# A change to a kernel

A Trainium2 kernel in raw Bass. Each change is traced through the code before it is run; then its result is given, and at the end why.

## The inputs

From the reference program:

~~~python
kernel_name = 'mk_gnn_resnorm_d4_gnn_r32_5cd20b'
~~~

The reference program's inputs, by name, type and shape:

~~~text
x: float32 [3125, 64]
src: int32 [103125]
dst: int32 [103125]
edge_attr_3: float32 [103125, 3]
edge_attr_32: float32 [103125, 32]
L0_gnn_W1: float32 [64, 64]
L0_gnn_a_src1: float32 [4, 16]
L0_gnn_a_dst1: float32 [4, 16]
L0_gnn_b1: float32 [64]
L0_gnn_W2: float32 [64, 64]
L0_gnn_a_src2: float32 [1, 64]
L0_gnn_a_dst2: float32 [1, 64]
L0_gnn_b2: float32 [64]
L1_gnn_q1_w: float32 [64, 64]
L1_gnn_q1_b: float32 [64]
L1_gnn_k1_w: float32 [64, 64]
L1_gnn_k1_b: float32 [64]
L1_gnn_v1_w: float32 [64, 64]
L1_gnn_v1_b: float32 [64]
L1_gnn_e1_w: float32 [32, 64]
L1_gnn_s1_w: float32 [64, 64]
L1_gnn_s1_b: float32 [64]
L1_gnn_q2_w: float32 [64, 64]
L1_gnn_q2_b: float32 [64]
L1_gnn_k2_w: float32 [64, 64]
L1_gnn_k2_b: float32 [64]
L1_gnn_v2_w: float32 [64, 64]
L1_gnn_v2_b: float32 [64]
L1_gnn_e2_w: float32 [32, 64]
L1_gnn_s2_w: float32 [64, 64]
L1_gnn_s2_b: float32 [64]
L1_gnn_skip_w: float32 [128, 64]
L1_gnn_skip_b: float32 [64]
L2_gnn_Wd1: float32 [3, 64]
L2_gnn_bd1: float32 [64]
L2_gnn_g1: float32 [64]
L2_gnn_b1: float32 [64]
L2_gnn_Wd2: float32 [64, 64]
L2_gnn_bd2: float32 [64]
L2_gnn_g2: float32 [64]
L2_gnn_b2: float32 [64]
L2_gnn_W1: float32 [64, 64]
L2_gnn_W2: float32 [64, 64]
L2_gnn_W3: float32 [64, 64]
~~~

## The kernel

This version passes the check below. Parts that the changes do not touch are left out, as marked.

~~~python
import numpy as np
import concourse.bass as bass
from concourse import mybir
from contextlib import ExitStack
N, E, D = 3125, 103125, 64
NP, NT = 125, 25
T = 128
J = 4
W = J * T
G = 102
U = 3
B = 6
assert B % U == 0 and G % B == 0
S = G * W
EP = 2 * S
TILES = EP // T
# ... lines 17 to 21 left out
PARTS = [(0, 9), (9, 8), (17, 8)]
P = len(PARTS)
KINDS = ["gat1", "gat2", "tc1", "tc2", "pt", "gc1", "gc2"]
CI, CB, CM, CN = 0, 128, 256, 320
CE, CO = CN + NT, CN + NT + 128
CW = CO + 128
def shape_constants():
    c = np.zeros((128, CW), np.float32)
    c[:, CI:CI + 128] = np.eye(128)
    c[:64, CB:CB + 64] = 1
    c[64:, CB + 64:CB + 128] = 1
    for k in range(2):
        c[k::2, CE + 128 * k:CE + 128 * k + 128] = np.eye(128)[k::2]
    f = np.arange(64)
    c[:64, CM:CM + 64] = f[:, None] // 16 == f[None, :] // 16
    c[:NP, CN:CN + NT] = np.arange(N).reshape(NP, NT)
    return c
def build(nc, a):
    f32, bf16, i32 = mybir.dt.float32, mybir.dt.bfloat16, mybir.dt.int32
    ALU, ACT, AX = mybir.AluOpType, mybir.ActivationFunctionType, mybir.AxisListType.X
    ds = bass.ds
    on_axis0 = lambda ap: bass.IndirectOffsetOnAxis(ap=ap, axis=0)
    ctx = ExitStack()
    def sb(name, shape, dt=f32):
        return ctx.enter_context(nc.sbuf_tensor(name, shape, dt))
    def dram(name, shape, dt=f32):
        return nc.dram_tensor(name, shape, dt, kind="Internal").ap()
    sems = {}
    def sem(name):
        if name not in sems:
            sems[name] = ctx.enter_context(nc.semaphore(name))
        return sems[name]
    def need(eng, name, value):
        if not isinstance(value, int) or value > 0:
            eng.wait_ge(sem(name), value)
    with ctx:
        table = dram("table", [N, 128])
        table3 = dram("table3", [N, 64])
        spread = dram("spread", [EP, 64])
        flags = dram("flags", [G, 2, 2 * W], bf16)
        ends = dram("ends", [EP, 128])
# ... lines 63 to 68 stand in the diff
        hmask, nid = cst[0:64, CM:CM + 64], cst[0:NP, CN:CN + NT]
        even, odd = cst[:, CE:CE + 128], cst[:, CO:CO + 128]
        X = sb("X", [NP, NT, D])
        H = sb("H", [NP, NT, D])
        scratch = [sb(f"scratch{i}", [128, NT, D]) for i in range(3)]
        tmp, SK = [t[0:NP] for t in scratch[0:2]], scratch[2][0:NP]
        TT = sb("TT", [128, NT, 256])
        R = sb("R", [NP, NT, 128])
        R3 = R[:, :, 0:64]
        xT = sb("xT", [65, NT, NP])
        h1T = sb("h1T", [65, NT, NP])
        starts = sb("starts", [NP, NT])
        endsn = sb("endsn", [NP, NT])
        has = sb("has", [NP, NT])
# ... lines 83 to 90 stand in the diff
        crossb = sb("crossb", [64, 1])
        wc = {"gat1": sb("wc_gat1", [65, 192]), "gat2": sb("wc_gat2", [65, 192]),
              "tc1": sb("wc_tc1", [65, 256]), "tc2": sb("wc_tc2", [65, 256]), "pt": sb("wc_pt", [65, 192])}
        wT = sb("wT", [64, 2, 64])
        avec = sb("avec", [64, 4])
        amat = sb("amat", [64, 2, 192])
        skw = sb("skw", [65, 2, 64])
        we = [sb(f"we{i}", [64, 128]) for i in range(2)]
        bias = sb("bias", [NP, 2, 64])
        wd1 = sb("wd1", [7, 128])
        wd2 = sb("wd2", [128, 128])
        pv4 = sb("pv4", [128, 6])
        mcol = sb("mcol", [128, 2])
        epsc = sb("epsc", [128, 1])
        Gt = [sb(f"Gt{i}", [128, J, 2, 128]) for i in range(U)]
        ix = [sb(f"ix{i}", [128, 2 * J], i32) for i in range(U)]
        xd = [sb(f"xd{i}", [128, J, 2, 64]) for i in range(U)]
        fl = [sb(f"fl{i}", [128, 2 * W], bf16) for i in range(U)]
        ea = [sb(f"ea{i}", [128, W]) for i in range(U)]
        ex = [sb(f"ex{i}", [128, W]) for i in range(U)]
        sr = sb("sr", [128, W])
        sl = sb("sl", [128, W])
        M = [sb(f"M{i}", [128, W + 1]) for i in range(U)]
        arg = sb("arg", [128, 2 * W])
        ap = sb("ap", [128, 2 * W])
        pv = sb("pv", [128, W])
        num = [sb(f"num{i}", [128, W]) for i in range(U)]
        den = [sb(f"den{i}", [128, W]) for i in range(U)]
        O = [sb(f"O{i}", [128, 2, J, 128]) for i in range(U)]
        O3 = [o[:, :, :, 0:64] for o in O]
        mg = sb("mg", [128, 3])
        mgb = sb("mgb", [64, 3])
        mw = sb("mw", [64, 6])
        parity = sb("parity", [64, 2])
        ps = [ctx.enter_context(nc.psum_tensor(f"ps{i}", [128, 512], f32)) for i in range(8)]
        pX, pS, pV, pR, pN, pD = ps[0], ps[1], ps[2:5], ps[5], ps[6], ps[7]
        flat = lambda t: t.rearrange("p t c -> p (t c)")
        bc = lambda t: t.unsqueeze(2).to_broadcast([NP, t.shape[1], 64])
# ... lines 129 to 141 left out
        K = 2 * J
# ... lines 143 to 150 left out
        first = parts(scratch[2])
# ... lines 152 to 160 left out
        def mlp_before(kind, it, m):
            m = m // 2 if m < LAG else G - U + LATE.index(m) if m in LATE else m - U
            return G * order(kind) + B * it + m
# ... lines 164 to 167 left out
        def mlp_lap(kind, it, b):
            return MG // U * order(kind) + it + b // U
        def batch_before(kind, it, i):
            return BATCHES * order(kind) + B // U * it + i
# ... lines 172 to 175 left out
        def mlp_load(sp, kind, it, c):
            b = c // 2
            q = b % U
            if b >= U or order(kind) > 0:
                sp.wait_ge(sem("mlp_products"), mlp_done(kind, it, c - 2 * U))
            g = MG * order(kind) + B // 2 * it + b
            sp.dma_start(mx[q][0:6, :], a["ea3"][ds(g, 1), :, :].rearrange("a p j -> p (a j)")) \
                .then_inc(sem(f"mlp_in{q}"), 16)
        def mlp_product(pe, kind, it, m):
            b = mlp_group(it, m)
            if m % 2:
                pe.wait_ge(sem("mlp_gelus"), mlp_done(kind, it, m - LAG))
                w, x = wd2[:, :], first[b % U]
# ... lines 189 to 191 left out
            need(pe, "mlp_kept", mlp_before(kind, it, m))
            pe.matmul(mu[:, :], w, x, start=True, stop=True).then_inc(sem("mlp_products"), 1)
        def mlp_keep(act, kind, it, m):
# ... lines 195 to 201 left out
            need(act, "mlp_variances", mlp_before(kind, it, m))
            act.activation(msq[:, :], u, ACT.Square).then_inc(sem("mlp_squared"), 1)
        def mlp_variance(pe, kind, it, m):
            i, column = batch_columns(m)
            pe.wait_ge(sem("mlp_squared"), mlp_done(kind, it, m))
            need(pe, "mlp_logged", batch_before(kind, it, i))
            need(pe, "mlp_roots_kept", batch_before(kind, it, i) - (m < G and m % U == 0))
            for j in range(J):
# ... lines 210 to 212 left out
        def batch_logs(act, kind, it, i):
            n = batch_before(kind, it, i)
            act.wait_ge(sem("mlp_variances"), mlp_done(kind, it, batch_layers(it, i)[-1]))
            need(act, "mlp_roots_turned", n)
# ... lines 217 to 220 left out
        def batch_turn(pe, kind, it, i):
            n = batch_before(kind, it, i)
            pe.wait_ge(sem("mlp_rooted"), n + 1)
            need(pe, "mlp_roots_kept", n)
            pe.transpose(rootT, root[:, :], ident).then_inc(sem("mlp_roots_turned"), 1)
        def batch_keep(dve, kind, it, i):
            dve.wait_ge(sem("mlp_roots_turned"), batch_before(kind, it, i) + 1)
            need(dve, "mlp_spread", mlp_before(kind, it, batch_layers(it, i)[0]))
            dve.tensor_copy(roots[:, :], rootT).then_inc(sem("mlp_roots_kept"), 1)
        def mlp_spread(pe, kind, it, m, product):
            i, row = batch_columns(m)
            pe.wait_ge(sem("mlp_roots_kept"), batch_before(kind, it, i) + 1)
            pe.wait_ge(sem("mlp_kept"), mlp_done(kind, it, product))
            need(pe, "mlp_scaled", mlp_before(kind, it, m))
            for j in range(J):
                r = row + 2 * j
# ... lines 237 to 243 left out
        def mlp_gelus(act, kind, it, i):
            layers = batch_layers(it, i)
            for m in layers:
                b, k = mlp_group(it, m), m % 2
                act.wait_ge(sem("mlp_scaled"), mlp_done(kind, it, m))
                if k and (b >= U or order(kind) > 0):
                    act.wait_ge(sem(f"mlp_stored{b % U}"), 16 * mlp_lap(kind, it, b))
                act.activation((second if k else first)[b % U], ring[m % (2 * U)], ACT.Gelu,
                               scale=pv4[:, 3 * k:3 * k + 1], bias=pv4[:, 1 + 3 * k:2 + 3 * k]) \
                    .then_inc(sem("mlp_gelus"), 1)
            for m in layers:
                if m % 2:
                    b = mlp_group(it, m)
                    act.wait_ge(sem("mlp_gelus"), mlp_done(kind, it, m))
                    act.dma_start(dist[ds(MG * order(kind) + B // 2 * it + b, 1), :, :]
                                  .rearrange("a p j -> p (a j)"), second[b % U]) \
                        .then_inc(sem(f"mlp_stored{b % U}"), 16)
        def spread_at(it, c, place):
            m = c - 5 if c % U == 2 and place == 0 else c - 4 if c % U == 2 or (c % U == 0 and place == 0) else -1
# ... lines 263 to 267 left out
        def mlp_step_pe(pe, kind, it, c, place):
            if place == 1 and c > 0 and mlp_here(it, c - 1):
                mlp_variance(pe, kind, it, c - 1)
            if spread_at(it, c, place) is not None:
                mlp_spread(pe, kind, it, spread_at(it, c, place), last_layer(it, c - 1))
            if place == 1 and mlp_here(it, c):
# ... lines 274 to 286 left out
        def mlp_step_dve(dve, kind, it, c, place):
            if c % U == 2 and c > U and place == 0:
                batch_keep(dve, kind, it, c // U - 1)
            m = c - 5 if (c % U, place) in ((0, 0), (2, 1)) else c - 4 if (c % U, place) == (0, 1) else -1
# ... lines 291 to 317 left out
        def mlp_tail_dve(dve, kind):
            full = G // U - 1
            mlp_scale(dve, kind, 0, G - U - 1)
            for i in (full, full + 1):
                batch_keep(dve, kind, 0, i)
                for m in batch_layers(0, i):
                    mlp_scale(dve, kind, 0, m)
            for q in range(U):
                dve.wait_ge(sem(f"mlp_stored{q}"), 16 * (MG // U) * (order(kind) + 1))
        def order(kind):
            return KINDS.index(kind)
        def base(kind):
            return G * (int(kind[-1]) - 1) if kind.startswith("gc") else G * order(kind)
        def count(kind, it, c):
            return base(kind) + B * it + c + 1
        def lap(it, c):
            return B // U * it + c // U
        def head(kind):
            return 2 * B if kind in MLP_IN else B
        def rows_merged(kind):
            return sum(1 if k.startswith("gc") else 2 for k in KINDS[:order(kind) + 1])
        def nload(kind):
            return 2 if kind.startswith("gc") else 4 if kind.startswith("gat") else 5
        def loads_before(kind):
            return 16 * (G // U) * sum(nload(k) for k in KINDS[:order(kind)])
        def uses(kind, it, c):
            return (G // U) * order(kind) + lap(it, c)
        def walk(eng, step, head=B):
            for c in range(head):
                step(0, c, c == 0, False)
            with eng.Fori(0, (G - B - head) // B) as it:
                for c in range(head, head + B):
                    step(it, c, False, False)
            for c in range(G - B, G):
# ... lines 352 to 368 stand in the diff
                    for h in range(2):
                        sp.dma_start(fl[s][64 * h:64 * h + 64, 0:W],
                                     flags[ds(g, 1), h, 0:W].to_broadcast([64, W])).then_inc(loaded, 16)
                    return
                need(sp, "shifted", n - U)
                need(sp, "values_turned", n - U)
                for h in range(2):
                    sp.dma_start(fl[s][64 * h:64 * h + 64, :], flags[ds(g, 1), h, :].to_broadcast([64, 2 * W])) \
                        .then_inc(loaded, 16)
                sv = spread.rearrange("(c g j p) f -> c g p j f", c=2, g=G, j=J)
                for h in range(2):
                    sp.dma_start(xd[s][:, :, h, :], sv[h, ds(g, 1)].rearrange("a p j f -> p (a j) f")) \
                        .then_inc(loaded, 16)
                if kind in ("tc1", "tc2"):
                    sp.dma_start(ea[s][0:64, :], a["ea32"][ds(g, 1), :, :].rearrange("a p j -> p (a j)")) \
                        .then_inc(loaded, 16)
                if kind == "pt":
                    sp.dma_start(ea[s][:, :], dist[ds(g, 1), :, :].rearrange("a p j -> p (a j)")) \
                        .then_inc(loaded, 16)
            walk(sp, step, head(kind))
        def pass_pool(pool, kind):
            gc = kind.startswith("gc")
            pool.wait_ge(sem("tables_written"), 16 * P * (order(kind) + 1))
            def step(it, c, first, last):
                s = c % U
                pool.wait_ge(sem(f"indices{s}"), 16 * (uses(kind, it, c) + 1))
                need(pool, "gc_turned" if gc else "values_turned", count(kind, it, c) - U)
                if not isinstance(it, int):
                    pool.nop(nofuse=True)
                for h in range(2):
                    for j in range(J):
                        k = h * J + j
                        src = table3 if gc else table
                        to = Gt[s][:, j, 0, 64 * h:64 * h + 64] if gc else Gt[s][:, j, h, :]
# ... lines 403 to 408 stand in the diff
            edge = None if gat else ident if kind == "pt" else we[int(kind == "tc2")]
            ek = 128 if kind == "pt" else 64
            VS = 2 if gat else U
            def turn(out, s, half, signal):
                if edge is not None:
                    pe.matmul(out[:, :], edge[0:ek, :], ea[s][0:ek, :], start=True, stop=False)
                for j in range(J):
                    rows = Gt[s][:, j, :, :].rearrange("p c f -> p (c f)")[:, half:256:2]
                    cols = out[:, T * j:T * j + T]
                    if edge is None:
                        last = pe.transpose(cols, rows, ident)
                    else:
                        last = pe.matmul(cols, rows, ident, start=False, stop=(j == J - 1))
                last.then_inc(sem(signal), 1)
            def turn_targets(it, c):
                s = c % U
                n = count(kind, it, c)
                pe.wait_ge(sem(f"loaded{s}"), loads_before(kind) + 16 * nload(kind) * (lap(it, c) + 1))
                need(pe, "spread_out", n - 1)
                for j in range(J):
                    last = pe.transpose(pX[:, T * j:T * j + T],
                                        xd[s][:, j, :, :].rearrange("p c f -> p (c f)"), ident)
                last.then_inc(sem("targets_turned"), 1)
            def turn_sources(it, c):
                s = c % U
                n = count(kind, it, c)
                pe.wait_ge(sem(f"{kind}_gathered{s}"), 2 * J * 16 * (lap(it, c) + 1))
                need(pe, "combined", n - 1)
                turn(pS, s, 0, "logits_turned")
                need(pe, "weighed", n - VS)
                turn(pV[c % VS], s, 1, "values_turned")
            def score(it, c):
                s = c % U
                n = count(kind, it, c)
                pe.wait_ge(sem("combined"), n)
                need(pe, "arguments", n - 1)
                pe.matmul(pR[:, :], bones8[:, :], sr[:, :], start=True, stop=True).then_inc(sem("scored"), 1)
            def turn_back(it, c):
# ... lines 447 to 449 left out
                need(pe, "evacuated", n - 1)
                for j in range(J):
# ... lines 452 to 458 left out
                for j in range(J):
                    last = pe.transpose(pN[:, T * j:T * j + T], num[s][:, T * j:T * j + T], ident)
                last.then_inc(sem("turned_back"), 1)
            def step(it, c, first, last):
# ... lines 463 to 473 left out
                if not first:
# ... lines 475 to 484 left out
        def sum_pe(pe, kind):
            def turn_back(it, c):
# ... lines 487 to 489 left out
                need(pe, "gc_evacuated", n - 1)
                for j in range(J):
                    last = pe.transpose(pN[:, T * j:T * j + T], num[s][:, T * j:T * j + T], ident)
                last.then_inc(sem("gc_back"), 1)
            def step(it, c, first, last):
                s = c % U
                n = count(kind, it, c)
                pe.wait_ge(sem(f"{kind}_gathered{s}"), 2 * J * 16 * (lap(it, c) + 1))
                need(pe, "gc_summed", n - U)
                for j in range(J):
                    turned = pe.transpose(pV[s][:, T * j:T * j + T], Gt[s][:, j, 0, :], ident)
                turned.then_inc(sem("gc_turned"), 1)
                if not first:
# ... lines 503 to 505 left out
        def merge_states(dve, kind, gc):
            chain = dve_chain(dve)
            if gc:
# ... lines 509 to 517 left out
            dve.wait_ge(sem("moved"), 16 * (order(kind) + 1))
            if gc:
                chain(dve.scalar_tensor_tensor(mw[:, 4:5], mgb[:, 1:2], cross[:, 0:1], mg[0:64, 1:2],
                                               ALU.mult, ALU.add))
            else:
                chain(dve.tensor_tensor(mw[:, 0:1], mgb[:, 0:1], crossb[:, :], ALU.add))
                chain(dve.tensor_tensor(mw[:, 1:2], mw[:, 0:1], mg[0:64, 0:1], ALU.max))
                chain(dve.tensor_tensor(mw[:, 2:3], mg[0:64, 0:1], mw[:, 1:2], ALU.subtract))
                chain(dve.tensor_tensor(mw[:, 3:4], mw[:, 0:1], mw[:, 1:2], ALU.subtract))
                dve.sem_inc(sem("merge_arg"), 1)
                dve.wait_ge(sem("merge_exp"), order(kind) + 1)
# ... lines 529 to 539 left out
        def sum_dve(dve, kind):
            def step(it, c, first, last):
                s = c % U
                n = count(kind, it, c)
                dve.wait_ge(sem(f"loaded{s}"), loads_before(kind) + 16 * nload(kind) * (lap(it, c) + 1))
                dve.wait_ge(sem("gc_turned"), n)
                need(dve, "gc_back", n - U)
                need(dve, "gc_summed", n - 1)
# ... lines 548 to 551 left out
        def pass_dve(dve, kind):
# ... lines 553 to 555 left out
            def spread_targets(it, c):
# ... lines 557 to 559 left out
                dve.wait_ge(sem(f"loaded{s}"), loads_before(kind) + 16 * nload(kind) * (lap(it, c) + 1))
                dve.tensor_tensor_scan(ex[s][:, :], fl[s][:, 0:W], pX[:, :], ex[s - 1][:, W - 1:W],
                                       ALU.mult, ALU.add).then_inc(sem("spread_out"), 1)
            def step(it, c, first, last):
# ... lines 564 to 576 left out
                if not first:
# ... lines 578 to 580 left out
                if gat:
                    need(dve, "turned_back", n - U)
# ... lines 583 to 591 left out
                if not first:
# ... lines 593 to 595 left out
                need(dve, "exponentiated", n - 1)
                dve.tensor_tensor(arg[:, W:2 * W], logit[:, :], M[s][:, 1:W + 1], ALU.subtract) \
# ... lines 598 to 601 left out
                if not first:
                    sum_numerators(it, c - 1)
                dve.wait_ge(sem("shifted"), n)
                dve.tensor_tensor(arg[:, 0:W], arg[:, 0:W], M[s][:, 1:W + 1], ALU.subtract) \
                    .then_inc(sem("decays"), 1)
            def weigh(it, c):
# ... lines 608 to 611 left out
                need(dve, "numerated", n - 1)
# ... lines 613 to 615 left out
            def sum_denominators(it, c):
                s = c % U
                n = count(kind, it, c)
                need(dve, "turned_back", n - U)
                need(dve, "denominated", n - 1)
# ... lines 621 to 636 left out
        def pass_act(act, kind):
            gc, gat = kind.startswith("gc"), kind.startswith("gat")
            w = 64 if gc else 128
            to = (ends3 if gc else ends).rearrange("(c g j p) f -> c g p j f", c=2, g=G, j=J)
            def exponentiate(it, c):
# ... lines 642 to 645 left out
                need(act, "denominated", n - 1)
                need(act, "numerated", n - 1)
                act.activation(ap[:, :], arg[:, :], ACT.Exp).then_inc(sem("exponentiated"), 1)
            def evacuate(it, c):
                s = c % U
                n = count(kind, it, c)
                act.wait_ge(sem("gc_back" if gc else "turned_back"), n)
                need(act, f"stored{s}", 32 * uses(kind, it, c))
                o = sem("gc_evacuated" if gc else "evacuated")
                for k, bank in enumerate([pN] if gc else [pN, pD]):
                    kept = act.activation(O[s][:, :, :, 64 * k:64 * k + 64],
                                          bank[:, :].rearrange("p (j c f) -> p c j f", j=J, c=2), ACT.Copy)
                kept.then_inc(o, 1)
                act.wait_ge(o, n)
                for h in range(2):
                    act.dma_start(to[h, ds(B * it + c, 1)].rearrange("a p j f -> p (a j) f"), O[s][:, h, :, 0:w]) \
                        .then_inc(sem(f"stored{s}"), 16)
            def step(it, c, first, last):
                s = c % U
                if gc:
# ... lines 666 to 668 left out
                if not first:
# ... lines 670 to 673 left out
            if not gc:
                evacuate(0, G - 1)
                act.wait_ge(sem("merge_arg"), order(kind) + 1)
                act.activation(mw[:, 2:4], mw[:, 2:4], ACT.Exp).then_inc(sem("merge_exp"), 1)
            if gat:
                mlp_tail_act(act, kind)
        def merge_sp(sp, kind):
            gc = kind.startswith("gc")
            sp.wait_ge(sem("last"), order(kind) + 1)
            sp.dma_start(mgb[:, :], mg[64:128, :]).then_inc(sem("moved"), 16)
            sp.wait_ge(sem("merged"), order(kind) + 1)
            for s in range(U):
                sp.wait_ge(sem(f"stored{s}"), 32 * (G // U) * (order(kind) + 1))
            if gc:
                sp.dma_start(ends3[S - 1, :].rearrange("(f a) -> f a", a=1), mw[:, 4:5]) \
                    .then_inc(sem("row_merged"), 16)
            else:
                for h in range(2):
                    sp.dma_start(ends[S - 1, 64 * h:64 * h + 64].rearrange("(f a) -> f a", a=1),
                                 mw[:, 4 + h:5 + h]).then_inc(sem("row_merged"), 16)
        SOFT = KINDS[:5]
        NORMS = ["gat2", "tc2", "pt", "gc2"]
        node_in = {"gat1": (X, xT), "gat2": (H, xT), "tc1": (X, xT), "tc2": (H, h1T), "pt": (X, xT)}
        def after(kind):
            return KINDS[order(kind) + 1] if kind != "gc2" else "out"
        def part_count(kind, q):
            return P * order(kind) + q + 1
        def tiles(q):
            return slice(PARTS[q][0], PARTS[q][0] + PARTS[q][1])
        def take_pool(pool, kind):
            gc = kind.startswith("gc")
            pool.wait_ge(sem("row_merged"), 16 * rows_merged(kind))
            for q in range(P):
                for t in range(NT)[tiles(q)]:
                    pool.indirect_dma_start(out=R3[:, t, :] if gc else R[:, t, :], out_offset=None,
                                            in_=(ends3 if gc else ends)[:, :],
                                            in_offset=on_axis0(idx_end[:, t:t + 1])) \
                        .then_inc(sem(f"taken{q}"), 16)
# ... lines 712 to 727 stand in the diff
                    .then_inc(sem("tables_written"), 16)
        def turns(q):
            t0, n = PARTS[q]
            return [(t, min(4, t0 + n - t)) for t in range(t0, t0 + n, 4)]
        def turns_before(kind, q, tag):
            done = 0
            for k in KINDS:
                for r in range(P):
                    if k == "pt":
                        if (kind, q, tag) == ("tc2", r, "h2"):
                            return done
                        done += len(turns(r))
                    if k in SOFT:
                        if (kind, q, tag) == (k, r, "x"):
                            return done
                        done += len(turns(r))
        def turn_nodes_pe(pe, kind, q, x, tag):
            b = turns_before(kind, q, tag)
            for k, (t0, m) in enumerate(turns(q)):
                need(pe, "nodes_kept", b + k - 1)
                for i in range(m):
                    last = pe.transpose(ps[7 * ((b + k) % 2)][0:64, NP * i:NP * i + NP], x[:, t0 + i, :],
                                        ident[0:NP, 0:NP])
                last.then_inc(sem("nodes_turned"), 1)
        def turn_nodes_act(act, kind, q, to, tag):
            b = turns_before(kind, q, tag)
            for k, (t0, m) in enumerate(turns(q)):
                act.wait_ge(sem("nodes_turned"), b + k + 1)
                act.activation(to[0:64, t0:t0 + m, :],
                               ps[7 * ((b + k) % 2)][0:64, 0:NP * m].rearrange("p (t n) -> p t n", n=NP), ACT.Copy) \
                    .then_inc(sem("nodes_kept"), 1)
        def tables_pe(pe, kind, q):
            x, to = node_in[kind]
            pe.wait_ge(sem(f"{kind}_features"), q + 1)
# ... lines 762 to 764 left out
            for t in range(NT)[tiles(q)]:
                need(pe, "tabled", NT * order(kind) + t - 1)
                pe.matmul(ps[5 + t % 2][0:NP, 0:w.shape[1]], to[:, t, :], w[:, :], start=True, stop=True) \
                    .then_inc(sem("multiplied"), 1)
        def tables_act(act, kind, q):
            turn_nodes_act(act, kind, q, node_in[kind][1], "x")
            w = wc[kind].shape[1]
            for t in range(NT)[tiles(q)]:
                act.wait_ge(sem("multiplied"), NT * order(kind) + t + 1)
                out = ps[5 + t % 2][0:NP, :]
                act.activation(TT[0:NP, t, 0:128].rearrange("p (f h) -> p h f", h=2),
                               out[:, 0:128].rearrange("p (h f) -> p h f", h=2), ACT.Copy)
                act.activation(TT[0:NP, t, 128:w], out[:, 128:w], ACT.Copy).then_inc(sem("tabled"), 1)
        def layer_norm(c, dve, kind, q, x):
            r = tiles(q)
# ... lines 780 to 787 left out
            dve.wait_ge(sem("deviations"), P * NORMS.index(kind) + q + 1)
            c(dve.reciprocal(d, d))
            c(dve.tensor_tensor(x, x, bc(d), ALU.mult))
        def sqrt_act(act, kind, q, tag):
            if tag == "std":
                act.wait_ge(sem("variances"), P * NORMS.index(kind) + q + 1)
            else:
                act.wait_ge(sem("squared_norms"), q + 1)
            act.activation(st1[1][:, tiles(q)], st1[0][:, tiles(q)], ACT.Sqrt) \
                .then_inc(sem("deviations" if tag == "std" else "norms"), 1)
        def divide(c, dve, q, out):
            r = tiles(q)
            c(dve.reciprocal(out, R[:, r, 64:128]))
            c(dve.tensor_tensor(out, out, R[:, r, 0:64], ALU.mult))
            c(dve.tensor_tensor(out, out, bc(has[:, r]), ALU.mult))
        def add_self_loops(c, dve, kind, q):
            r = tiles(q)
            pairs = lambda t: t.rearrange("p t (i k) -> p t i k", k=2)
            packed = pairs(R[:, r, 64:128])
            own = pairs(TT[0:NP, r, 0:128])
            logit, value = own[:, :, :, 0], own[:, :, :, 1]
            s0, top, sk, h = tmp[0][:, r, :], tmp[1][:, r, :], SK[:, r, :], H[:, r, :]
            c(dve.tensor_tensor(s0, logit, TT[0:NP, r, 128:192], ALU.add))
            c(dve.scalar_tensor_tensor(flat(s0), flat(s0), 0.2, flat(s0), ALU.mult, ALU.max))
            for k in range(2):
                c(dve.tensor_tensor(pairs(sk)[:, :, :, k], packed[:, :, :, 1],
                                    has[:, r].unsqueeze(2).to_broadcast([NP, PARTS[q][1], 32]), ALU.mult))
            c(dve.tensor_scalar(st1[0][:, r], has[:, r], -1.0, BIG, ALU.add, ALU.mult))
            c(dve.tensor_tensor(sk, sk, bc(st1[0][:, r]), ALU.add))
            c(dve.tensor_tensor(top, sk, s0, ALU.max))
            c(dve.tensor_tensor(s0, s0, top, ALU.subtract))
            c(dve.tensor_tensor(sk, sk, top, ALU.subtract))
# ... lines 820 to 826 left out
            c(dve.tensor_tensor(s0, s0, value, ALU.mult))
            c(dve.tensor_tensor(sk, sk, s0, ALU.add))
            c(dve.tensor_tensor(h, h, sk, ALU.mult))
        def post_dve(dve, kind, q):
            c = dve_chain(dve)
            r = tiles(q)
            x, h, sk, t0, t1 = X[:, r, :], H[:, r, :], SK[:, r, :], tmp[0][:, r, :], tmp[1][:, r, :]
            dve.wait_ge(sem(f"taken{q}"), 16 * PARTS[q][1] * (order(kind) + 1))
            if kind == "gat1":
# ... lines 836 to 840 left out
                c(dve.tensor_scalar(t1, t1, -1.0, None, ALU.add))
                c(dve.scalar_tensor_tensor(flat(h), flat(h), 0.0, flat(t1), ALU.max, ALU.add))
# ... lines 843 to 854 left out
            elif kind in ("tc1", "tc2"):
                divide(c, dve, q, h)
                c(dve.tensor_tensor(h, h, TT[0:NP, r, 192:256], ALU.add))
# ... lines 858 to 871 left out
            else:
                c(dve.tensor_tensor(h if kind == "gc1" else t1, R3[:, r, :], bc(dinv[:, r]), ALU.mult))
                if kind == "gc1":
                    c(dve.tensor_tensor(sk, h, bc(dinv[:, r]), ALU.mult))
                else:
                    c(dve.tensor_tensor(h, h, x, ALU.add))
                    c(dve.tensor_tensor(h, h, t1, ALU.add))
# ... lines 879 to 881 left out
        def post_act(act, kind, q):
            r = tiles(q)
# ... lines 884 to 896 left out
        def post_pe(pe, kind, q):
# ... lines 898 to 902 left out
            for t in range(NT)[tiles(q)]:
                if t >= 2:
                    pe.wait_ge(sem("skip_added"), t - 1)
                if t == tiles(q).start and q > 0:
                    pe.wait_ge(sem("tabled"), NT * order("pt") + t)
# ... lines 908 to 910 left out
        DI = TT[:, :, :].rearrange("p t c -> p (t c)").bitcast(i32)
# ... lines 912 to 916 left out
        rows_i = R[:, :, :].bitcast(i32)
        fbuf = O[0][0:G, :, :, :].rearrange("p c j f -> p (c j f)").bitcast(bf16)
        def setup_sp(sp):
# ... lines 920 to 926 left out
            for c in range(2):
                load(cur[:, W * c:W * c + W], d[c, 1:S + 1].rearrange("(g w) -> g w", w=W))
                load(prv[:, W * c:W * c + W], d[c, 0:S].rearrange("(g w) -> g w", w=W))
            load(heads_i, a["heads"].unsqueeze(0).to_broadcast([NP, TILES]))
            load(midd[:, :], a["mid"].unsqueeze(0).to_broadcast([64, 2]))
# ... lines 932 to 935 left out
            row = lambda v: v.rearrange("(a f) -> a f", a=1)
            for k, v in enumerate(["L0_gnn_a_src1", "L0_gnn_a_dst1", "L0_gnn_a_src2", "L0_gnn_a_dst2"]):
                load(avec[:, k:k + 1], col(a[v].rearrange("h c -> (h c)")))
            for k in (1, 2):
                w = wc[f"tc{k}"]
                for i, q in enumerate("kvqs"):
                    load(w[0:64, 64 * i:64 * i + 64], a[f"L1_gnn_{q}{k}_w"][:, :])
                    load(w[64:65, 64 * i:64 * i + 64], row(a[f"L1_gnn_{q}{k}_b"]))
                for c in range(2):
                    load(we[k - 1][DE * c:DE * c + DE, 64 * c:64 * c + 64], a[f"L1_gnn_e{k}_w"][:, :])
                load(bias[:, k - 1, :], a[f"L0_gnn_b{k}"].unsqueeze(0).to_broadcast([NP, 64]))
            load(skw[0:64, 0, :], a["L1_gnn_skip_w"][0:64, :])
            load(skw[0:64, 1, :], a["L1_gnn_skip_w"][64:128, :])
            load(skw[64:65, 1, :], row(a["L1_gnn_skip_b"]))
            for i, q in enumerate(["W2", "W3", "W1"]):
                load(wc["pt"][0:64, 64 * i:64 * i + 64], a[f"L2_gnn_{q}"][:, :])
            for c in range(2):
                load(wd1[3 * c:3 * c + 3, 64 * c:64 * c + 64], a["L2_gnn_Wd1"][:, :])
                load(wd1[6:7, 64 * c:64 * c + 64], row(a["L2_gnn_bd1"]))
                load(wd2[64 * c:64 * c + 64, 64 * c:64 * c + 64], a["L2_gnn_Wd2"][:, :])
                for i, q in enumerate(["g1", "b1", None, "g2", "b2"]):
                    if q:
                        load(pv4[64 * c:64 * c + 64, i:i + 1], col(a[f"L2_gnn_{q}"]))
                load(bd2row[:, 64 * c:64 * c + 64], row(a["L2_gnn_bd2"]))
            assert n[0] == 16 * LOADS, n[0] // 16
            sv = spread.rearrange("e f -> (e f)").rearrange("(p k z) -> p k z", p=128, z=2 * W)
            for k in range(EP * 64 // 128 // (2 * W)):
                sp.dma_start(sv[:, k, :], arg[:, :]).then_inc(sem("spread_zero"), 16)
            sp.wait_ge(sem("flags_made"), 1)
            for c in range(2):
                sp.dma_start(flags[:, c, :], fbuf[:, 2 * W * c:2 * W * c + 2 * W]).then_inc(sem("flags_out"), 16)
            sp.wait_ge(sem("starts_made"), 1)
            sp.dma_start(starts_d[0:N].rearrange("(p t) -> p t", t=NT), starts[:, :]).then_inc(sem("starts_out"), 16)
            sp.dma_start(starts_d[N:N + 1].unsqueeze(0), ecol[:, :]).then_inc(sem("starts_out"), 16)
            sp.wait_ge(sem("starts_out"), 32)
            sp.dma_start(endsn[:, :], starts_d[1:N + 1].rearrange("(p t) -> p t", t=NT)).then_inc(sem("ends_in"), 16)
            sp.wait_ge(sem("flags_out"), 32)
            sp.wait_ge(sem("spread_zero"), 16 * (EP * 64 // 128 // (2 * W)))
        LOADS = 5 + 1 + 1 + 2 + 1 + 4 + 2 * (8 + 2 + 1) + 3 + 3 + 2 * (1 + 1 + 1 + 4 + 1)
        bd2row = sb("bd2row", [1, 128])
        ecol = sb("ecol", [1, 1])
        def setup_pool(pool):
            pool.wait_ge(sem("tile_index"), 1)
# ... lines 979 to 984 stand in the diff
                pe.matmul(ps[6][0:64, 192 * k:192 * k + 192], wT[:, k, :], amat[:, k, :], start=True, stop=True) \
                    .then_inc(sem("gat_weights"), 1)
            pe.matmul(ps[7][:, 0:1], bd2row[:, :], cst[0:1, CI:CI + 1], start=True, stop=True) \
                .then_inc(sem("bd2_turned"), 1)
        def setup_dve(dve):
            c = dve_chain(dve)
            for t in (xT, h1T):
                dve.memset(t[64:65, :, :], 1.0)
            for x in mx:
                dve.memset(x, 1.0)
            dve.memset(pV[2][:, :], 0.0)
            dve.memset(pv4[:, 5:6], 0.0)
            for t in (we[0], we[1], wd1, wd2):
                dve.memset(t[:, :], 0.0)
            for w in (wc["gat1"], wc["gat2"], wc["pt"]):
                dve.memset(w[64:65, :], 0.0)
            dve.memset(ecol[:, :], float(E))
            for s in (ex[U - 1], num[U - 1], den[U - 1], M[U - 1]):
                dve.memset(s[:, :], 0.0)
            dve.memset(mg[:, :], 0.0)
            dve.memset(epsc[:, :], EPS)
            c(dve.memset(arg[:, :], 0.0))
            dve.sem_inc(sem("cleared"), 1)
            dve.wait_ge(sem("setup_loaded"), 16 * LOADS)
            c(dve.tensor_copy(picks.rearrange("p (r f) -> p r f", f=64),
                              ident[0:U * K, 0:U * K].unsqueeze(2).to_broadcast([U * K, U * K, 64])))
            for k in range(2):
                c(dve.tensor_copy(amat[:, k, 64:128], ident[0:64, 0:64]))
                for i in range(2):
                    block = amat[:, k, 128 * i:128 * i + 64]
                    mask = bones[0:64, 0:64] if k else hmask
                    c(dve.tensor_scalar(block, mask, avec[:, 2 * k + i:2 * k + i + 1], None, ALU.mult))
            c(dve.tensor_reduce(parity[:, 0:1], even[0:64, :], AX, ALU.add))
            c(dve.tensor_reduce(parity[:, 1:2], odd[0:64, :], AX, ALU.add))
            c(dve.tensor_scalar(bones8[:, :], bones, float(D) ** -0.5, None, ALU.mult))
            for t, p in ((wd1, 7), (wd2, 128), (bd2row, 1)):
                v = t[:, :].rearrange("p (c f) -> p c f", c=2)
                c(dve.tensor_reduce(mcol[0:p, :], v, AX, ALU.add))
                c(dve.tensor_scalar(mcol[0:p, :], mcol[0:p, :], -1.0 / D, None, ALU.mult))
                c(dve.tensor_tensor(v, v, mcol[0:p, :].unsqueeze(2).to_broadcast([p, 2, 64]), ALU.add))
            c(dve.tensor_scalar(wc["pt"][0:64, 0:64], wc["pt"][0:64, 0:64], -1.0, None, ALU.mult))
            dve.sem_inc(sem("amat_made"), 1)
            for k in range(2):
                dve.wait_ge(sem("gat_weights"), 2)
                c(dve.tensor_copy(wc[f"gat{k + 1}"][0:64, :], ps[6][0:64, 192 * k:192 * k + 192]))
            dve.wait_ge(sem("bd2_turned"), 1)
            c(dve.tensor_copy(pv4[:, 2:3], ps[7][:, 0:1]))
            for k in range(2):
                f = fbuf[:, 2 * W * k:2 * W * k + 2 * W]
                c(dve.tensor_tensor(f[:, 0:W], cur[:, W * k:W * k + W], prv[:, W * k:W * k + W], ALU.is_equal))
                c(dve.tensor_scalar(f[:, W:2 * W], f[:, 0:W], -1.0, BIG, ALU.add, ALU.mult))
# ... lines 1036 to 1041 stand in the diff
                c(dve.tensor_reduce(st1[0][:, t:t + 1], less[:, 0:TILES], AX, ALU.add))
            c(dve.tensor_scalar(st1[0][:, :], st1[0][:, :], -1.0, 0.0, ALU.add, ALU.max))
            c(dve.tensor_copy(idx_t[:, :], st1[0][:, :]))
            dve.sem_inc(sem("tile_index"), 1)
            dve.wait_ge(sem("rows_in"), 16 * NT)
            c(dve.tensor_copy(R[:, :, :], rows_i))
            c(dve.tensor_tensor(R[:, :, :], R[:, :, :], nid.unsqueeze(2).to_broadcast([NP, NT, 128]), ALU.is_lt))
            c(dve.tensor_reduce(starts[:, :], R[:, :, :], AX, ALU.add))
            c(dve.scalar_tensor_tensor(starts[:, :], st1[0][:, :], float(T), starts[:, :], ALU.mult, ALU.add))
            dve.sem_inc(sem("starts_made"), 1)
            dve.wait_ge(sem("ends_in"), 16)
            deg, t1, t2 = st1[1], st1[2], st1[3]
            c(dve.tensor_tensor(deg[:, :], endsn[:, :], starts[:, :], ALU.subtract))
            c(dve.tensor_scalar(has[:, :], deg[:, :], 0.0, None, ALU.is_gt))
            c(dve.tensor_scalar(st1[0][:, :], deg[:, :], 1.0, None, ALU.max))
            dve.sem_inc(sem("degrees"), 1)
            dve.wait_ge(sem("degree_root"), 1)
            c(dve.reciprocal(dinv[:, :], dinv[:, :]))
            c(dve.tensor_tensor(dinv[:, :], dinv[:, :], has[:, :], ALU.mult))
            c(dve.tensor_scalar(t1[:, :], endsn[:, :], -1.0, 0.0, ALU.add, ALU.max))
            c(dve.tensor_scalar(t1[:, :], t1[:, :], float(S - 1), None, ALU.min))
            c(dve.tensor_scalar(t2[:, :], starts[:, :], -1.0, float(3 * S - 1), ALU.mult, ALU.add))
            in_b = deg
            c(dve.tensor_scalar(in_b[:, :], starts[:, :], float(S), None, ALU.is_ge))
            c(dve.tensor_tensor(t2[:, :], t2[:, :], t1[:, :], ALU.subtract))
# ... lines 1067 to 1084 stand in the diff
            act.activation(dinv[:, :], st1[0][:, :], ACT.Sqrt).then_inc(sem("degree_root"), 1)
        block = ctx.enter_context(nc.Block())
        @block.sync
        def _(sp):
            setup_sp(sp)
            for q in range(P):
                write_table(sp, KINDS[0], q)
            for kind in KINDS:
                if kind == "pt":
                    for q in range(U):
                        sp.wait_ge(sem(f"mlp_stored{q}"), 16 * (G // U))
                pass_sp(sp, kind)
                merge_sp(sp, kind)
                for q in range(P):
                    if kind != "gc2":
                        write_table(sp, after(kind), q)
                    else:
                        sp.wait_ge(sem("out_features"), q + 1)
                        sp.dma_start(a["out"].rearrange("(p t) c -> p t c", t=NT)[:, tiles(q), :], X[:, tiles(q), :]) \
                            .then_inc(sem("written"), 16)
            sp.wait_ge(sem("written"), 16 * P)
        @block.gpsimd
        def _(pool):
            setup_pool(pool)
            pool.wait_ge(sem("gat1_features"), P)
            pool.wait_ge(sem("spread_zero"), 16 * (EP * 64 // 128 // (2 * W)))
            for kind in KINDS:
                if kind in SOFT:
                    scatter_pool(pool, kind)
                pass_pool(pool, kind)
                take_pool(pool, kind)
        @block.tensor
        def _(pe):
            setup_pe(pe)
            for q in range(P):
                tables_pe(pe, KINDS[0], q)
            for kind in KINDS:
                (pass_pe if kind in SOFT else sum_pe)(pe, kind)
                for q in range(P):
# ... lines 1124 to 1127 left out
        def _(dve):
            setup_dve(dve)
            for kind in KINDS:
                (pass_dve if kind in SOFT else sum_dve)(dve, kind)
                for q in range(P):
                    post_dve(dve, kind, q)
        @block.scalar
        def _(act):
            setup_act(act)
            for q in range(P):
                tables_act(act, KINDS[0], q)
            for kind in KINDS:
                pass_act(act, kind)
                for q in range(P):
# ... lines 1142 to 1148 left out
def lay_out(inputs):
    f = {k: np.asarray(v) for k, v in inputs.items()}
    def streams(v, pad):
        v = np.concatenate([v, np.full((EP - E,) + v.shape[1:], pad, v.dtype)])
        return np.stack([v[:S], v[S:][::-1]])
    src = streams(f["src"], 0).reshape(2, G, J, T)
    dst = np.concatenate([f["dst"], np.full(EP - E, N, f["dst"].dtype)])
    both = streams(f["dst"], N)
    arrays = {
        "x": f["x"],
        "consts": shape_constants(),
        "src_g": np.ascontiguousarray(src.transpose(1, 3, 0, 2).reshape(G, T, 2 * J)),
# ... lines 1161 to 1163 left out
        "mid": np.ascontiguousarray(dst[S - 1:S + 1]),
# ... lines 1165 to 1173 left out
def kernel(**inputs):
# ... lines 1175 to 1182 left out
    a["out"] = nc.dram_tensor("out_0", (N, D), mybir.dt.float32, kind="ExternalOutput").ap()
# ... lines 1184 to 1186 left out
~~~

## The check

Each version is built for the chip and then run in the instruction-level simulator with its race detector on. The run must end, and the outputs must be finite and agree with the reference within bounds. A version can fail by a data race, a semaphore race, a deadlock, NaN or inf, wrong values, a read of memory that it has not written, or a refusal by the build. The simulator fills memory that was never written with NaN and refuses most reads of bytes that still belong to an earlier tile.

## Change 1, to the kernel above

~~~diff
--- before.py
+++ after.py
@@ -63,6 +63,7 @@
         ends3 = dram("ends3", [EP, 64])
         dist = dram("dist", [G, 128, W])
         starts_d = dram("starts_d", [N + 1])
+        targets = dram("targets", [N, 64])
         cst = sb("cst", [128, CW])
         ident, bones = cst[:, CI:CI + 128], cst[:, CB:CB + 128]
         bones8 = sb("bones8", [128, 128])
@@ -83,8 +84,10 @@
         dinv = sb("dinv", [NP, NT])
         st1 = [sb(f"st{i}", [NP, NT]) for i in range(4)]
         idx_end = sb("idx_end", [NP, NT], i32)
-        idx_a = sb("idx_a", [NP, NT], i32)
-        idx_b = sb("idx_b", [NP, NT], i32)
+        idx_first = sb("idx_first", [NP, NT], i32)
+        idx_cross = sb("idx_cross", [2, 3], i32)
+        cross_end = sb("cross_end", [2, 1])
+        cross_row = sb("cross_row", [2, 64])
         idx_t = sb("idx_t", [NP, NT], i32)
         midd = sb("midd", [64, 2], i32)
         cross = sb("cross", [64, 1])
@@ -352,17 +355,23 @@
                 step(0, c, False, c == G - 1)
         def pass_sp(sp, kind):
             gc = kind.startswith("gc")
+            def load_indices(it, c):
+                s = c % U
+                need(sp, f"{kind}_gathered{s}", 2 * J * 16 * lap(it, c))
+                sp.dma_start(ix[s][:, :], a["src_g"][ds(B * it + c, 1), :, :].rearrange("a p j -> p (a j)")) \
+                    .then_inc(sem(f"indices{s}"), 16)
+            for c in range(U):
+                load_indices(0, c)
             if not gc:
-                sp.wait_ge(sem(f"{kind}_spread"), 16 * 2 * NT)
+                sp.wait_ge(sem(f"{kind}_spread"), 16 * (NT + 1))
             def step(it, c, first, last):
                 s = c % U
                 g = B * it + c
                 n = count(kind, it, c)
                 if kind in MLP_IN and c % 2 == 0:
                     mlp_load(sp, kind, it, c)
-                need(sp, f"{kind}_gathered{s}", 2 * J * 16 * lap(it, c))
-                sp.dma_start(ix[s][:, :], a["src_g"][ds(g, 1), :, :].rearrange("a p j -> p (a j)")) \
-                    .then_inc(sem(f"indices{s}"), 16)
+                if c >= U:
+                    load_indices(it, c)
                 loaded = sem(f"loaded{s}")
                 if gc:
                     need(sp, "gc_summed", n - U)
@@ -403,6 +412,8 @@
                         pool.indirect_dma_start(out=to, out_offset=None, in_=src[:, :],
                                                 in_offset=on_axis0(ix[s][:, k:k + 1])) \
                             .then_inc(sem(f"{kind}_gathered{s}"), 16)
+                if first and not gc:
+                    scatter_crossing(pool, kind)
             walk(pool, step, head(kind))
         def pass_pe(pe, kind):
             gat = kind.startswith("gat")
@@ -712,16 +723,25 @@
         def scatter_pool(pool, kind):
             for t in range(NT):
                 pool.wait_ge(sem("tabled"), NT * order(kind) + t + 1)
-                for ix_ in (idx_a, idx_b):
-                    pool.indirect_dma_start(out=spread[:, :], out_offset=on_axis0(ix_[:, t:t + 1]),
-                                            in_=TT[0:NP, t, 128:192], in_offset=None,
-                                            bounds_check=EP - 1, oob_is_err=False) \
-                        .then_inc(sem(f"{kind}_spread"), 16)
+                pool.indirect_dma_start(out=spread[:, :], out_offset=on_axis0(idx_first[:, t:t + 1]),
+                                        in_=TT[0:NP, t, 128:192], in_offset=None,
+                                        bounds_check=EP - 1, oob_is_err=False) \
+                    .then_inc(sem(f"{kind}_spread"), 16)
+            pool.wait_ge(sem("targets_written"), 16 * P * (order(kind) + 1))
+            pool.indirect_dma_start(out=cross_row[:, :], out_offset=None, in_=targets[:, :],
+                                    in_offset=on_axis0(idx_cross[:, 0:1])).then_inc(sem("cross_taken"), 16)
+        def scatter_crossing(pool, kind):
+            pool.wait_ge(sem("cross_taken"), 16 * (order(kind) + 1))
+            pool.indirect_dma_start(out=spread[:, :], out_offset=on_axis0(idx_cross[:, 2:3]),
+                                    in_=cross_row[:, :], in_offset=None,
+                                    bounds_check=EP - 1, oob_is_err=False).then_inc(sem(f"{kind}_spread"), 16)
         def write_table(sp, kind, q):
             if kind in SOFT:
                 sp.wait_ge(sem("tabled"), NT * order(kind) + tiles(q).stop)
                 sp.dma_start(table.rearrange("(p t) c -> p t c", t=NT)[:, tiles(q), :], TT[0:NP, tiles(q), 0:128]) \
                     .then_inc(sem("tables_written"), 16)
+                sp.dma_start(targets.rearrange("(p t) c -> p t c", t=NT)[:, tiles(q), :],
+                             TT[0:NP, tiles(q), 128:192]).then_inc(sem("targets_written"), 16)
             else:
                 sp.wait_ge(sem(f"{kind}_features"), q + 1)
                 sp.dma_start(table3.rearrange("(p t) c -> p t c", t=NT)[:, tiles(q), :], SK[:, tiles(q), :]) \
@@ -979,6 +999,9 @@
             for t in range(NT):
                 pool.indirect_dma_start(out=rows_i[:, t, :], out_offset=None, in_=a["dst_rows"][:, :],
                                         in_offset=on_axis0(idx_t[:, t:t + 1])).then_inc(sem("rows_in"), 16)
+            pool.wait_ge(sem("ends_in"), 16)
+            pool.indirect_dma_start(out=cross_end[:, :], out_offset=None, in_=starts_d.unsqueeze(1),
+                                    in_offset=on_axis0(idx_cross[:, 1:2])).then_inc(sem("cross_end"), 16)
         def setup_pe(pe):
             pe.wait_ge(sem("amat_made"), 1)
             for k in range(2):
@@ -1036,6 +1059,8 @@
             dve.sem_inc(sem("flags_made"), 1)
             c(dve.tensor_tensor(cross[:, :], midd[:, 0:1], midd[:, 1:2], ALU.is_equal))
             c(dve.tensor_scalar(crossb[:, :], cross[:, :], -1.0, BIG, ALU.add, ALU.mult))
+            c(dve.tensor_copy(idx_cross[:, 0:1], midd[0:2, 1:2]))
+            c(dve.tensor_scalar(idx_cross[:, 1:2], midd[0:2, 1:2], 1.0, None, ALU.add))
             c(dve.tensor_copy(heads, heads_i))
             for t in range(NT):
                 c(dve.tensor_scalar(less[:, 0:TILES], heads, nid[:, t:t + 1], None, ALU.is_lt))
@@ -1067,18 +1092,23 @@
             c(dve.tensor_tensor(t2[:, :], t2[:, :], in_b[:, :], ALU.mult))
             c(dve.tensor_tensor(t1[:, :], t1[:, :], t2[:, :], ALU.add))
             c(dve.tensor_copy(idx_end[:, :], t1[:, :]))
+            c(dve.tensor_scalar(in_b[:, :], starts[:, :], float(S), None, ALU.is_lt))
+            c(dve.tensor_scalar(t1[:, :], endsn[:, :], -1.0, float(3 * S), ALU.mult, ALU.add))
+            c(dve.tensor_tensor(t2[:, :], starts[:, :], t1[:, :], ALU.subtract))
+            c(dve.tensor_tensor(t2[:, :], t2[:, :], in_b[:, :], ALU.mult))
+            c(dve.tensor_tensor(t1[:, :], t1[:, :], t2[:, :], ALU.add))
             def place(out, value, keep):
-                c(dve.tensor_tensor(keep, keep, has[:, :], ALU.mult))
                 c(dve.tensor_scalar(value, value, -OOB, None, ALU.add))
                 c(dve.tensor_tensor(value, value, keep, ALU.mult))
                 c(dve.tensor_scalar(value, value, OOB, None, ALU.add))
-                c(dve.tensor_copy(out[:, :], value))
-            c(dve.tensor_copy(t1[:, :], starts[:, :]))
-            c(dve.tensor_scalar(t2[:, :], starts[:, :], float(S), None, ALU.is_lt))
-            place(idx_a, t1[:, :], t2[:, :])
-            c(dve.tensor_scalar(t1[:, :], endsn[:, :], -1.0, float(3 * S), ALU.mult, ALU.add))
-            c(dve.tensor_scalar(t2[:, :], endsn[:, :], float(S), None, ALU.is_gt))
-            place(idx_b, t1[:, :], t2[:, :])
+                c(dve.tensor_copy(out, value))
+            place(idx_first[:, :], t1[:, :], has[:, :])
+            row, keep = t1[0:2, 0:1], t2[0:2, 0:1]
+            dve.wait_ge(sem("cross_end"), 16)
+            c(dve.tensor_scalar(row, cross_end[:, :], -1.0, float(3 * S), ALU.mult, ALU.add))
+            c(dve.tensor_scalar(keep, nid[0:2, 0:1], 0.0, None, ALU.is_equal))
+            c(dve.tensor_tensor(keep, keep, cross[0:2, :], ALU.mult))
+            place(idx_cross[:, 2:3], row, keep)
             dve.sem_inc(sem("gat1_features"), P)
         def setup_act(act):
             act.wait_ge(sem("degrees"), 1)
~~~

### Trace

**Step 1. The diff, hunk by hunk.**
- a) DRAM tensor `targets` [3125, 64] is added.
- b) `idx_a` and `idx_b` go. `idx_first` [125, 25], `idx_cross` [2, 3], `cross_end` [2, 1] and `cross_row` [2, 64] come.
- c) `pass_sp`: index loads for c = 0..2 move ahead of the spread wait, whose target becomes 16·26.
- d) `pass_pool`: `scatter_crossing` follows the first step's gathers.
- e) `scatter_pool`: one scatter per tile, then a gather `targets` → `cross_row`. `write_table` also fills `targets`.
- f) `setup_pool`: a gather from `starts_d` into `cross_end`.
- g) `setup_dve`: `idx_cross` columns 0 and 1 early, `idx_first` and column 2 late.

**Step 2. Is the new index arithmetic equivalent?** S = 102·512 = 52224, and stream b is reversed, so edge e ≥ S sits at 3S−1−e. The old code wrote `starts` when starts < S and 3S−endsn when endsn > S. The new code sets t1 = 3S−endsn, t2 = (starts−t1)·(starts<S), and t1 += t2. That gives `starts` below S and 3S−endsn otherwise. Only a node with starts < S and endsn > S needs both rows. With destinations grouped in order, it is the node for which `mid[0] == mid[1]`, which `cross` holds. All values stay below 2^24, so fp32 is exact apart from the OOB constant, whose line is left out but which the old `place` used the same way.

**Step 3. The dropped `keep *= has`.** `place(idx_first[:, :], t1[:, :], has[:, :])` passes `has` itself as `keep`. `place` only reads `keep`, so `has` survives for later users. Nodes without edges go to OOB and `bounds_check=EP - 1, oob_is_err=False` skips them. `in_b` is `deg`, last used for `idx_end`; its overwrite comes later in the `c(...)` chain.

**Step 4. Column 2 of `idx_cross`.** `nid` holds 25p + t, so `nid[0:2, 0:1]` is 0 and 25, and the equality keeps partition 0 only. Times `cross[0:2, :]`, row 0 gets 3S−end for a crossing node and OOB otherwise; row 1 is always OOB. No row is written twice. Both inputs of each DVE instruction start at partition 0.

**Step 5. Who writes `cross_end` before it is read?** Columns 0 and 1 come from `midd`, after `setup_loaded`, and before `dve.sem_inc(sem("tile_index"), 1)`, for which the pool waits. The gather then waits `ends_in` ≥ 16. SP issues that DMA only after `sp.wait_ge(sem("starts_out"), 32)`, so both pieces of `starts_d` have landed. Index node+1 is at most 3125, inside [3126]. DVE reads after `dve.wait_ge(sem("cross_end"), 16)`, and both partitions were gathered. DVE does not need this gather to produce `starts_made`, so no cycle forms.

**Step 6. Can DVE's write of column 2 meet the pool's index read?** The gather reads column 1 and has finished before that write. The later scatter reads column 2 after `gat1_features` reaches P, which DVE raises last.

**Step 7. `targets` and `cross_row`.** `write_table` waits `tabled` to `tiles(q).stop`, then sends parts of 9, 8 and 8 tiles. The five soft kinds come first in KINDS, so `targets_written` stands at 48·(order+1) after each one: 48 for gat1, 240 for pt. The pool waits for precisely that, with no later increment possible yet. The gather therefore sees the whole table, and dst[S] is a real node because S < E = 103125. `cross_taken` rises by 16 per kind and is awaited at 16·(order+1).

**Step 8. Reuse in the next kind.** Would a new write to `targets` or `cross_row` overtake an old read? SP waits `{kind}_spread` ≥ 416, which is 25 scatters plus the crossing one, and that one follows the `cross_taken` wait. SP's next `write_table` comes after. The pool's next gather into `cross_row` waits for the new `tabled`, which follows features, the finished pass and hence SP's loads. `TT[..., 128:192]` is likewise held: its two readers, the scatters and the `targets` DMA, both lead into that count before the next tables.

**Step 9. Does the new order deadlock?** The crossing scatter now lies behind step 0's gathers, which need `indices0` and `tables_written`. Under the old placement of index loads, SP would sit in the spread wait first. Here `for c in range(U): load_indices(0, c)` precedes the wait. For gat1, `values_turned` is needed at 1−3 < 0, so no wait; for gat2 at 103−3 = 100, already reached by gat1's 102. The eight gathers and the crossing scatter go out, 416 is reached, and SP proceeds.

**Step 10. Index loads counted.** c = 0, 1, 2 are preloaded, and steps with c ≥ 3 load themselves. The head gives c = 3..5 (or ..11), the loop starts at c = 6 or 12, and the tail is c = 96..101 with it = 0. Each slot still gets 34 loads per kind, matching `16 * (uses(kind, it, c) + 1)`. Lap 1 (c = 3) waits gathered0 ≥ 128, all eight gathers of lap 0.

**Step 11. Early overwrite of `ix` and `Gt`.** The loads no longer follow the spread wait. Could the prior kind's gathers still read `ix`? PE waited for the full `gathered` counts, and `merge_sp` waits `last`, `merged` and the stores; `write_table` then waits the new `tabled`. Those close it on SP. `Gt[0..2]` are refilled only after the prior kind's `values_turned` (gat2: 100, 101, 102), which follows the logits reads of the same slots.

**Step 12. Scatter against readers of `spread`.** Reads of the previous kind ended before the new `tabled`. Reads of this kind follow 416, the sum of all increments. The Trainium skill notes that DMAs on one engine are not ordered in completion; the full count covers that, and the destinations are distinct rows. The zero fill is awaited by `spread_zero` in the pool.

**Step 13. Legality and space.** Plain HWDGE copies into `targets` use the same view shape as `table`. Indirect DMAs are on the pool queue, the place the Trainium skill gives for them. SBUF grows by 172 bytes raw; the full total cannot be formed because buffers are in left-out lines. The tensor and semaphore both named `cross_end` are different kinds of object; no printed line shows them sharing a namespace.

**Step 14. Weighing.** The riskiest new access is the late crossing scatter into `spread`. It is closed by `sp.wait_ge(sem(f"{kind}_spread"), 16 * (NT + 1))` and by the preloaded indices that stop a cycle. No fault survives; the remaining doubt lies in left-out lines and small indirect DMA details. The forecast is that the version passes.

Verdict before the run: it passes the check (chance of passing: 85 in 100).

### Result

The version passed the check.

## Why change 1 passed

A near version deadlocked:

~~~text
DeadlockException: Deadlock detected!
simulate(): machine quiescent with 29 timeline(s) still parked — deadlock:
  core 0 I-13265: parked on SemWait { wait: SyncWait { sync_type: semaphore, id: 180, ant_name: Some("targets_turned"), wait_mode: sem_ge_imm, wait_value: Some(1), wait_reg: None }, receive_overhead_ns: 11 }
  core 0 I-17654: parked on SemWait { wait: SyncWait { sync_type: semaphore, id: 201, ant_name: Some("arguments"), wait_mode: sem_ge_imm, wait_value: Some(1), wait_reg: None }, receive_overhead_ns: 4 }
[cut]
~~~

From that version to this one:

~~~diff
--- before.py
+++ after.py
@@ -356,4 +356,11 @@
         def pass_sp(sp, kind):
             gc = kind.startswith("gc")
+            def load_indices(it, c):
+                s = c % U
+                need(sp, f"{kind}_gathered{s}", 2 * J * 16 * lap(it, c))
+                sp.dma_start(ix[s][:, :], a["src_g"][ds(B * it + c, 1), :, :].rearrange("a p j -> p (a j)")) \
+                    .then_inc(sem(f"indices{s}"), 16)
+            for c in range(U):
+                load_indices(0, c)
             if not gc:
                 sp.wait_ge(sem(f"{kind}_spread"), 16 * (NT + 1))
@@ -364,7 +371,6 @@
                 if kind in MLP_IN and c % 2 == 0:
                     mlp_load(sp, kind, it, c)
-                need(sp, f"{kind}_gathered{s}", 2 * J * 16 * lap(it, c))
-                sp.dma_start(ix[s][:, :], a["src_g"][ds(g, 1), :, :].rearrange("a p j -> p (a j)")) \
-                    .then_inc(sem(f"indices{s}"), 16)
+                if c >= U:
+                    load_indices(it, c)
                 loaded = sem(f"loaded{s}")
                 if gc:
~~~

The riskiest point is the placement of the crossing scatter. `scatter_crossing(pool, kind)` now runs inside `pass_pool`'s first step, behind that step's eight gathers, and those wait for `sem(f"indices{s}")`. SP meanwhile waits `sp.wait_ge(sem(f"{kind}_spread"), 16 * (NT + 1))`, which is 416. The 25 tile scatters give 400, and only the crossing scatter gives the last 16. What keeps this from closing into a ring is `for c in range(U): load_indices(0, c)` standing before that wait, so `indices0` rises without the spread count.

The near version issued the index load inside `step`, after the wait. SP stood at 400 of 416, the Pool queue stood at the `indices0` wait, and neither could move. No `loaded0` increment followed. The message fits: I-13265 is parked on `targets_turned` ≥ 1, which PE raises only after `loaded0`, and I-17654 on `arguments` ≥ 1, further downstream. The SP and Pool waits are not in the printed part of the message; they follow from the printed code of the near version, where each of the two queues must stop at its wait. The rule comes from the code: a queue issues in order, so a wait cannot depend on an instruction placed behind it, even through another queue. The preload is the only difference between the two versions.

On a chip. No chip run of this version is shown, and a pass in the simulator leaves that open.

The trace in hindsight. The forecast was right. Step 9 decided it: it named the ring, the old placement that would close it, and the preload that opens it, and the near version's run bears it out. Step 10's counts hold: 34 loads per slot and 128 for lap 1. Step 7's 48 and 240 and step 13's 172 bytes hold too.

Step 8 has a false phrase: "its two readers, the scatters and the `targets` DMA". `add_self_loops` also reads `TT[0:NP, r, 128:192]` on DVE, so there are three printed readers; its call site lies in left-out lines, so that order was not closed on the page.

Step 2 rested on the left-out OOB line, and step 13 left a shared name open; the pass settles the first for the simulator, and the build that came before it settles the name.

To carry over. When a DMA that feeds a semaphore total is moved behind other work on its queue, list what that work waits for, and check that the queue waiting for the total issues those feeds before its wait.
